# A change to a kernel

A Trainium2 kernel in raw Bass. Each change is traced through the code before it is run; then its result is given, and at the end why.

## The inputs

From the reference program:

~~~python
kernel_name = 'mk_adj_resnorm_d1_adj_r2_a04717'
_drawn_inputs = setup_inputs
def setup_inputs(seed: int=0):
    np.random.seed(seed)
    _w = jnp.asarray
    def _rec_inputs():
        import jax
        import jax.numpy as jnp
        _gk = jax.random.key(seed)
        x = -0.0005207 + 1.001 * jax.random.normal(jax.random.fold_in(_gk, 1), (8192, 128), jnp.float32)
        _w = (1.0 + jnp.arange(8192, dtype=jnp.float32)) ** (-0.5)
        _w = _w / _w.mean()
        _pij = jnp.clip(0.000244141 * _w[:, None] * _w[None, :], 0.0, 1.0)
        _a = jax.random.uniform(jax.random.fold_in(_gk, 2), (8192, 8192)) < _pij
        _a = jnp.logical_or(_a, jnp.eye(8192, dtype=bool))
        _af = _a.astype(jnp.float32)
        _af = _af * jax.random.uniform(jax.random.fold_in(_gk, 3), (8192, 8192), jnp.float32, 0.05, 1)
        adj = _af
        return (x, adj)
    x, adj = _rec_inputs()
    def _L0_gnn_setup():
        import jax, jax.numpy as jnp
        import numpy as np
        N, DIM = (8192, 128)
        def _gru_cell(x, h, W_ih, W_hh, b_ih, b_hh):
            gi = x @ W_ih.T + b_ih
            gh = h @ W_hh.T + b_hh
            i_r, i_z, i_n = jnp.split(gi, 3, axis=-1)
            h_r, h_z, h_n = jnp.split(gh, 3, axis=-1)
            r = jax.nn.sigmoid(i_r + h_r)
            z = jax.nn.sigmoid(i_z + h_z)
            n = jnp.tanh(i_n + r * h_n)
            return (1.0 - z) * n + z * h
        key = jax.random.key(seed)
        ks = jax.random.split(key, 8)
        states = jax.random.normal(ks[0], (N, DIM), dtype=jnp.float32)
        adj = jax.random.uniform(ks[1], (N, N), dtype=jnp.float32)
        s = 1.0 / np.sqrt(DIM)
        W_msg = jax.random.uniform(ks[2], (DIM, DIM), minval=-s, maxval=s, dtype=jnp.float32)
        b_msg = jax.random.uniform(ks[3], (DIM,), minval=-s, maxval=s, dtype=jnp.float32)
        W_ih = jax.random.uniform(ks[4], (3 * DIM, DIM), minval=-s, maxval=s, dtype=jnp.float32)
        W_hh = jax.random.uniform(ks[5], (3 * DIM, DIM), minval=-s, maxval=s, dtype=jnp.float32)
        b_ih = jax.random.uniform(ks[6], (3 * DIM,), minval=-s, maxval=s, dtype=jnp.float32)
        b_hh = jax.random.uniform(ks[7], (3 * DIM,), minval=-s, maxval=s, dtype=jnp.float32)
        return {'states': states, 'adj': adj, 'W_msg': W_msg, 'b_msg': b_msg, 'W_ih': W_ih, 'W_hh': W_hh, 'b_ih': b_ih, 'b_hh': b_hh}
    _L0_gnn_all = _L0_gnn_setup()
    _L0_gnn_in = {k: v for k, v in _L0_gnn_all.items() if k in ('W_msg', 'b_msg', 'W_ih', 'W_hh', 'b_ih', 'b_hh')}
    del _L0_gnn_all
    return {'x': x, 'adj': adj, 'L0_gnn_W_msg': _L0_gnn_in['W_msg'], 'L0_gnn_b_msg': _L0_gnn_in['b_msg'], 'L0_gnn_W_ih': _L0_gnn_in['W_ih'], 'L0_gnn_W_hh': _L0_gnn_in['W_hh'], 'L0_gnn_b_ih': _L0_gnn_in['b_ih'], 'L0_gnn_b_hh': _L0_gnn_in['b_hh']}
def setup_inputs(seed=0):
    import zlib
    import numpy as np
    out = dict(_drawn_inputs(seed))
    spreads = {}
    factors = {'L0_gnn_b_msg': 8.0, 'L0_gnn_b_ih': 3.106, 'L0_gnn_b_hh': 4.993}
    for name, (base, spread) in spreads.items():
        noise = np.random.default_rng([zlib.crc32(name.encode()), seed]).standard_normal(out[name].shape)
        drawn = base * np.exp(spread * noise) if base else spread * noise
        out[name] = jnp.asarray(drawn.astype(out[name].dtype))
    for name, factor in factors.items():
        out[name] = (out[name] * factor).astype(out[name].dtype)
    return out
~~~

## The kernel

This version passes the check below. Parts that the changes do not touch are left out, as marked.

~~~python
import concourse.bass as bass
from concourse import mybir
from contextlib import ExitStack
def gated_graph_layer(nc, x, adj, w_msg, b_msg, w_ih, w_hh, b_ih, b_hh, out):
    fp32 = mybir.dt.float32
    f32r = mybir.dt.float32r
    ALU = mybir.AluOpType
    ACT = mybir.ActivationFunctionType
    LANES = 32
    P = 128
    QUADS = P // LANES
    N, D = x.shape
    SPAN = N // QUADS
    BLOCKS = SPAN // LANES
    PER = 4
    SPLIT = PER - 1
    TILES = BLOCKS // PER
    ROWS = PER * P
    GROUPS = ROWS // LANES
    CHUNKS = 4
    QUARTERS = 4
    PIECES = BLOCKS // PER
    PIECES_CHUNK = PIECES // CHUNKS
    COLS = PIECES_CHUNK * PER * LANES
    RAW = 2
    RING = 4
    HALVES = 2
    CHUNK_INC = 16 * QUADS
    HALF = COLS // 2
    WARM_UP = 10
    EPS = 1e-5
    LAG = 2
    SP_BANDS = (0, 1)
    ACT_BANDS = (2, 3)
    adj_v = adj.rearrange("(t g c) (h j) -> h t c g j", t=TILES, g=GROUPS, h=QUADS)
    x_v = x.rearrange("(h b c) d -> h c b d", h=QUADS, c=LANES)
    rows_v = x.rearrange("(t p h) d -> t p h d", h=QUADS, t=TILES)
    out_v = out.rearrange("(t p h) d -> t p h d", h=QUADS, t=TILES)
    def chunk_count(t, q):
        return CHUNK_INC * (CHUNKS // RAW * t + q // RAW + (1 if q % RAW else 0))
    def x_blocks(q):
        return slice(q * BLOCKS // QUARTERS, (q + 1) * BLOCKS // QUARTERS)
    def x_tiles(q):
        return slice(q * TILES // QUARTERS, (q + 1) * TILES // QUARTERS)
    def low_by_vector(q):
        return q % 2 == 1
    def split_blocks(s):
        return PER if s % PER == PER - 1 else SPLIT
    def pool_blocks(s):
        return (SPLIT, SPLIT - 1, SPLIT, 2)[s % PER]
    def vector_blocks(s):
        return range(pool_blocks(s), split_blocks(s))
    def ve_lows(s):
        return sum(len(vector_blocks(k)) for k in range(s)) if s >= 0 else ve_lows(s + PIECES) - VE_TILE
    VE_TILE = sum(len(vector_blocks(k)) for k in range(PIECES))
    ctx = ExitStack()
    with ctx:
        def sb(name, shape, dt=fp32):
            return ctx.enter_context(nc.sbuf_tensor(name, shape, dt))
        def bank(name):
            return ctx.enter_context(nc.psum_tensor(name, [P, ROWS], fp32))
        def sem(name):
            return ctx.enter_context(nc.semaphore(name))
        raw = sb("raw", [P, RAW, GROUPS, COLS])
        turned = sb("turned", [P, RING, PER, ROWS])
        highs = [sb(f"high{k}", [P, split_blocks(PER - HALVES + k) * ROWS], f32r) for k in range(HALVES)]
        lows_of = [sb(f"low{k}", [P, split_blocks(PER - HALVES + k) * ROWS], f32r) for k in range(HALVES)]
# ... lines 68 to 72 left out
        work = sb("work", [P, 3, ROWS])
        x_stage = raw[:, RAW // 2:, :, :].rearrange("p s g c -> p (s g c)").rearrange("p (b d) -> p b d", d=D)
        x_split = x_stage.rearrange("p (t b) d -> p t (b d)", b=PER)
        agg, mixed, half_hn = (work[:, k, :] for k in range(3))
        tanh_z = half_hn
        y = mixed.rearrange("p (h d) -> p h d", d=D)
        state_high = sb("state_high", [P, ROWS], f32r)
        state_low = sb("state_low", [P, ROWS], f32r)
        msg_high, msg_low = state_high, state_low
        rows = sb("rows", [P, QUADS, D])
        stats = sb("stats", [P, QUADS, 6])
        moments = sb("moments", [P, QUADS, 2])
        rstd = sb("rstd", [P, QUADS])
        var_eps = sb("var_eps", [P, QUADS])
        four_eps = sb("four_eps", [P, QUADS])
        zero = sb("zero", [P, QUADS])
        waited = sb("waited", [P, 1])
        minus_mean = sb("minus_mean", [P, QUADS])
        shift = sb("shift", [P, QUADS])
        minus_half = sb("minus_half", [P, QUADS])
# ... lines 93 to 95 left out
        w_msg_t = sb("w_msg_t", [P, D])
        w_high = sb("w_high", [P, 6, D], f32r)
        w_low = sb("w_low", [P, 6, D], f32r)
        ident = sb("ident", [P, P])
        bias = sb("bias", [P, 7])
        half_bias = sb("half_bias", [P, 3])
        sums = (bank("ps_even"), bank("ps_odd"))
        ps_m = bank("ps_m")
        ps_h = bank("ps_h")
        ps_r = bank("ps_r")
        ps_z = bank("ps_z")
        ps_n = bank("ps_n")
        ps_high = bank("ps_high")
        W_IR, W_IZ, W_IN, W_HR, W_HZ, W_HN = range(6)
        B_MSG, B_IR, B_IZ, B_IN, B_HR, B_HZ, B_HN = range(7)
        raw_in = [sem(f"raw_in{k}") for k in range(RAW)]
        x_in = [sem(f"x_in{k}") for k in range(QUARTERS)]
        w_in = sem("w_in")
        x_whole_done = sem("x_whole_done")
        x_high_done = sem("x_high_done")
        x_low_done_ve = sem("x_low_done_ve")
        x_low_done_pool = sem("x_low_done_pool")
        half_in = [sem(f"half_in{k}") for k in range(HALVES)]
# ... lines 119 to 125 left out
        piece_used = sem("piece_used")
# ... lines 127 to 133 left out
        agg_done = sem("agg_done")
# ... lines 135 to 138 left out
        msg_mm = sem("msg_mm")
        relu_done = sem("relu_done")
        msg_high_done = sem("msg_high_done")
        msg_done = sem("msg_done")
        r_mm = sem("r_mm")
        z_mm = sem("z_mm")
        n_mm = sem("n_mm")
        hn_done = sem("hn_done")
        r_done = sem("r_done")
        z_done = sem("z_done")
        gated = sem("gated")
        cand_in = sem("cand_in")
        cand_done = sem("cand_done")
        state_scaled = sem("state_scaled")
        cand_scaled = sem("cand_scaled")
        hn_mm = sem("hn_mm")
        total_done = sem("total_done")
        sum_turned = sem("sum_turned")
        stats_done = sem("stats_done")
        moments_done = sem("moments_done")
        var_done = sem("var_done")
        rstd_done = sem("rstd_done")
        mean_done = sem("mean_done")
        shift_done = sem("shift_done")
        normed = sem("normed")
        stored = sem("stored")
        block = ctx.enter_context(nc.Block())
        @block.sync
        def _(sp):
            def load_x(q):
                for h in SP_BANDS:
                    sp.dma_start(x_stage[LANES * h:LANES * (h + 1), x_blocks(q), :],
                                 x_v[h, :, x_blocks(q), :]).then_inc(x_in[q], 16)
            def load_half(k):
                cols = slice(k * HALF, (k + 1) * HALF)
                for h in SP_BANDS:
                    sp.dma_start(raw[LANES * h:LANES * (h + 1), 0, :, cols],
                                 adj_v[h, 0, :, :, cols]).then_inc(half_in[k], 16)
            def await_split():
                sp.wait_ge(x_whole_done, QUARTERS)
                sp.wait_ge(x_high_done, 2 * QUARTERS)
                sp.wait_ge(x_low_done_ve, QUARTERS)
                sp.wait_ge(x_low_done_pool, QUARTERS)
            def load_chunk(t, q):
                slot = q % RAW
                for h in SP_BANDS:
                    sp.dma_start(raw[LANES * h:LANES * (h + 1), slot, :, :],
                                 adj_v[h, t, :, :, q * COLS:(q + 1) * COLS]).then_inc(raw_in[slot], 16)
            def next_chunk(t, q):
                sp.wait_ge(piece_turned, PIECES * t + PIECES_CHUNK * (q - RAW + 1))
                load_chunk(t, q)
            def load_rows(t):
                if not isinstance(t, int) or t:
                    sp.wait_ge(state_turned, t)
                sp.dma_start(rows[:, :, :], rows_v[t]).then_inc(rows_in, 16)
            def store(u):
                sp.wait_ge(normed, QUADS * (u + 1))
                sp.dma_start(out_v[u], y).then_inc(stored, 16)
            def store_quad(u, h):
                sp.wait_ge(normed, QUADS * u + h + 1)
                sp.dma_start(out_v[u, :, h], y[:, h, :]).then_inc(stored, 16)
            load_x(0)
            load_x(1)
            sp.dma_start(w_rows[:, 0, :], w_msg).then_inc(w_in, 16)
            sp.dma_start(w_rows[:, 1:4, :], w_ih.rearrange("(k e) d -> e k d", e=P)).then_inc(w_in, 16)
            sp.dma_start(bias_rows[1:4, :], b_ih.rearrange("(k e) -> k e", e=P)).then_inc(w_in, 16)
            load_x(2)
            load_x(3)
            load_half(0)
            load_half(1)
# ... lines 209 to 216 left out
                    load_rows(1)
            with sp.Fori(2, TILES) as t:
                for q in range(CHUNKS):
                    if q == 2:
                        store(t - 2)
                    next_chunk(t, q)
                    if q == 0:
                        load_rows(t)
            store(TILES - 2)
            for h in range(QUADS):
                store_quad(TILES - 1, h)
            sp.wait_ge(stored, 16 * (TILES - 1 + QUADS))
        @block.vector
        def _(ve):
            def split_x(q):
                ve.wait_ge(x_in[q], 16 * QUADS)
                nc.vector.tensor_copy(x_high[:, x_tiles(q), :],
                                      x_split[:, x_tiles(q), 0:SPLIT * D]).then_inc(x_high_done, 1)
                last = (q + 1) * PER - 1
                nc.vector.tensor_copy(x_high_last[:, q, :], x_split[:, last, SPLIT * D:]).then_inc(x_high_done, 1)
                nc.vector.tensor_copy(x_whole[:, q, :, :],
                                      x_split[:, last - SPLIT:last, SPLIT * D:]).then_inc(x_whole_done, 1)
                if low_by_vector(q):
                    ve.wait_ge(x_high_done, 2 * (q + 1))
                    nc.vector.tensor_tensor(x_low_last[:, q, :], x_split[:, last, SPLIT * D:],
                                            x_high_last[:, q, :].bitcast(fp32), ALU.subtract).then_inc(x_low_done_ve, 1)
                    nc.vector.tensor_tensor(x_low[:, x_tiles(q), :], x_split[:, x_tiles(q), 0:SPLIT * D],
                                            x_high[:, x_tiles(q), :].bitcast(fp32),
                                            ALU.subtract).then_inc(x_low_done_ve, 1)
            def turn(t, s, first):
                q, k = divmod(s, PIECES_CHUNK)
                if first and q == 0:
                    if k % (PIECES_CHUNK // HALVES) == 0:
                        ve.wait_ge(half_in[k // (PIECES_CHUNK // HALVES)], CHUNK_INC)
                elif k == 0:
                    ve.wait_ge(raw_in[q % RAW], chunk_count(t, q))
                if first and s == RING - 1:
                    ve.wait_ge(warmed, 1)
                if not first or s >= RING:
                    ve.wait_ge(high_used, PIECES * t + s - RING + 1)
                    ve.wait_ge(low_done, PIECES * t + s - RING + 1)
                    if vector_blocks(s - RING):
                        ve.wait_ge(ve_low_done, VE_TILE * t + ve_lows(s - RING + 1))
# ... lines 260 to 262 left out
            def subtract_low(t, s, b, first):
                done = VE_TILE * t + ve_lows(s) + b - pool_blocks(s)
                ve.wait_ge(high_copied, done + 1)
                if not first or s >= HALVES:
                    ve.wait_ge(piece_used, PIECES * t + s - HALVES + 1)
                nc.vector.tensor_tensor(lows_of[s % HALVES][:, b * ROWS:(b + 1) * ROWS], turned[:, s % RING, b, :],
                                        ps_high[:, :], ALU.subtract).then_inc(ve_low_done, 1)
            def lows(t, s, first):
                for back in range(LAG, LAG + 2):
                    k = s - back
                    if k < 0 and first:
                        continue
                    tile, piece = (t, k) if k >= 0 else (t - 1, PIECES + k)
                    for b in vector_blocks(piece):
                        if b - pool_blocks(piece) == back - LAG:
                            subtract_low(tile, piece, b, first and k >= 0)
            def early(t, s):
                if s == 15:
                    ve.wait_ge(state_high_done, t + 1)
                    nc.vector.tensor_tensor(state_low[:, :], ps_h[:, :], state_high[:, :].bitcast(fp32),
                                            ALU.subtract).then_inc(state_done, 1)
            def gru(u, s):
                if s == 6:
                    ve.wait_ge(msg_high_done, u + 1)
                    nc.vector.tensor_tensor(msg_low[:, :], ps_m[:, :], msg_high[:, :].bitcast(fp32),
                                            ALU.subtract).then_inc(msg_done, 1)
                if s == 9:
                    ve.wait_ge(r_done, u + 1)
                    if not isinstance(u, int) or u:
                        ve.wait_ge(stored, 16 * u)
                    nc.vector.scalar_tensor_tensor(mixed, ps_r[:, :], 1.0, half_hn,
                                                   ALU.add, ALU.mult).then_inc(gated, 1)
                if s == 10:
                    ve.wait_ge(gated, u + 1)
                    ve.wait_ge(n_mm, u + 1)
                    nc.vector.tensor_tensor(mixed, ps_n[:, :], mixed, ALU.add).then_inc(cand_in, 1)
                if s == 11:
                    ve.wait_ge(z_done, u + 1)
                    nc.vector.scalar_tensor_tensor(ps_h[:, :], tanh_z, 3.0, ps_h[:, :],
                                                   ALU.add, ALU.mult).then_inc(state_scaled, 1)
                    ve.wait_ge(cand_done, u + 1)
                    nc.vector.scalar_tensor_tensor(mixed, tanh_z, 1.0, ps_n[:, :],
                                                   ALU.subtract, ALU.mult).then_inc(cand_scaled, 1)
                    ve.wait_ge(state_scaled, u + 1)
                    ve.wait_ge(cand_scaled, u + 1)
                    nc.vector.tensor_tensor(mixed, ps_h[:, :], mixed, ALU.subtract).then_inc(total_done, 1)
                if s == 14:
                    ve.wait_ge(sum_turned, u + 1)
                    for h in range(QUADS):
                        nc.vector.bn_stats(stats[:, h, :], ps_m[:, h * D:(h + 1) * D]).then_inc(stats_done, 1)
                    ve.wait_ge(stats_done, QUADS * (u + 1))
                    nc.vector.tensor_copy(waited[:, :], zero[:, 0:1])
                    for h in range(QUADS):
                        nc.vector.bn_aggr(moments[:, h, :], stats[:, h, :]).then_inc(moments_done, 1)
            def prepare_weights():
                ve.wait_ge(w_done, 2)
                nc.vector.tensor_tensor(half_bias[:, 0:2], bias[:, B_IR:B_IR + 2], bias[:, B_HR:B_HR + 2],
                                        ALU.add).then_inc(bias_done, 1)
                nc.vector.tensor_copy(half_bias[:, 2:3], bias[:, B_HN:B_HN + 1]).then_inc(bias_done, 1)
                ve.wait_ge(w_high_done, 2)
                nc.vector.tensor_tensor(w_low[:, 0:3, :], ps_h[:, D:4 * D].rearrange("p (k d) -> p k d", d=D),
                                        w_high[:, 0:3, :].bitcast(fp32), ALU.subtract).then_inc(w_low_done, 1)
                nc.vector.tensor_tensor(w_low[:, 3:6, :], ps_m[:, 0:3 * D].rearrange("p (k d) -> p k d", d=D),
                                        w_high[:, 3:6, :].bitcast(fp32), ALU.subtract).then_inc(w_low_done, 1)
                ve.wait_ge(bias_done, 2)
                nc.vector.tensor_scalar(half_bias[:, :], half_bias[:, :], 0.5, None,
                                        ALU.mult).then_inc(bias_done, 1)
            nc.vector.memset(zero[:, :], 0.0).then_inc(consts_done, 1)
            nc.vector.memset(four_eps[:, :], 4 * EPS).then_inc(consts_done, 1)
            nc.vector.memset(minus_half[:, :], -0.5).then_inc(consts_done, 1)
            for q in range(QUARTERS):
                split_x(q)
# ... lines 335 to 339 left out
            with ve.Fori(1, TILES) as t:
                for s in range(PIECES):
                    turn(t, s, False)
                    lows(t, s, False)
                    gru(t - 1, s)
                    early(t, s)
            for s in range(PIECES - LAG, PIECES):
                for b in vector_blocks(s):
                    subtract_low(TILES - 1, s, b, False)
            for s in range(PIECES):
                gru(TILES - 1, s)
        @block.scalar
        def _(act):
            def load_x(q):
                for h in ACT_BANDS:
                    act.dma_start(x_stage[LANES * h:LANES * (h + 1), x_blocks(q), :],
                                  x_v[h, :, x_blocks(q), :]).then_inc(x_in[q], 16)
            def load_half(k):
                cols = slice(k * HALF, (k + 1) * HALF)
                for h in ACT_BANDS:
                    act.dma_start(raw[LANES * h:LANES * (h + 1), 0, :, cols],
                                  adj_v[h, 0, :, :, cols]).then_inc(half_in[k], 16)
            def await_split():
                act.wait_ge(x_whole_done, QUARTERS)
                act.wait_ge(x_high_done, 2 * QUARTERS)
                act.wait_ge(x_low_done_ve, QUARTERS)
                act.wait_ge(x_low_done_pool, QUARTERS)
            def load_chunk(t, q):
                slot = q % RAW
                for h in ACT_BANDS:
                    act.dma_start(raw[LANES * h:LANES * (h + 1), slot, :, :],
                                  adj_v[h, t, :, :, q * COLS:(q + 1) * COLS]).then_inc(raw_in[slot], 16)
            def next_chunk(t, s, last):
                q, k = divmod(s, PIECES_CHUNK)
                if k == PIECES_CHUNK - 1:
                    act.wait_ge(piece_turned, PIECES * t + s + 1)
                    if q + RAW < CHUNKS:
                        load_chunk(t, q + RAW)
                    elif not last:
                        load_chunk(t + 1, q + RAW - CHUNKS)
            def round_high(t, s, first):
                act.wait_ge(piece_turned, PIECES * t + s + 1)
                if not first or s >= HALVES:
                    act.wait_ge(high_used, PIECES * t + s - HALVES + 1)
                    act.wait_ge(low_done, PIECES * t + s - HALVES + 1)
                    if vector_blocks(s - HALVES):
                        act.wait_ge(high_copied, VE_TILE * t + ve_lows(s - HALVES + 1))
                n = split_blocks(s)
                nc.scalar.activation(highs[s % HALVES][:, 0:n * ROWS],
                                     turned[:, s % RING, 0:n, :].rearrange("p b r -> p (b r)"),
                                     ACT.Copy).then_inc(high_done, 1)
            def copy_high(t, s, b, first):
                done = VE_TILE * t + ve_lows(s) + b - pool_blocks(s)
                act.wait_ge(high_done, PIECES * t + s + 1)
                if not first or ve_lows(s) + b - pool_blocks(s):
                    act.wait_ge(ve_low_done, done)
                nc.scalar.activation(ps_high[:, :], highs[s % HALVES][:, b * ROWS:(b + 1) * ROWS].bitcast(fp32),
                                     ACT.Copy).then_inc(high_copied, 1)
            def copy_highs(t, s, first):
                for back in range(2):
                    k = s - back
                    if k < 0 and first:
                        continue
                    tile, piece = (t, k) if k >= 0 else (t - 1, PIECES + k)
                    for b in vector_blocks(piece):
                        if b - pool_blocks(piece) == back:
                            copy_high(tile, piece, b, first and k >= 0)
            def early(t, s):
                if s == 13:
                    act.wait_ge(state_turned, t + 1)
                    nc.scalar.activation(state_high[:, :], ps_h[:, :], ACT.Copy).then_inc(state_high_done, 1)
            def gru(u, s, odd):
                if s == 2:
                    copy_agg(u, odd)
                    act.wait_ge(hn_mm, u + 1)
                    if not isinstance(u, int) or u:
                        act.wait_ge(cand_scaled, u)
                    nc.scalar.activation(half_hn, ps_n[:, :], ACT.Identity, bias=half_bias[:, 2:3],
                                         scale=0.5).then_inc(hn_done, 1)
                if s == 4:
                    act.wait_ge(msg_mm, u + 1)
                    nc.scalar.activation(ps_m[:, :], ps_m[:, :], ACT.Relu,
                                         bias=bias[:, B_MSG:B_MSG + 1]).then_inc(relu_done, 1)
                    act.wait_ge(relu_done, u + 1)
                    nc.scalar.activation(msg_high[:, :], ps_m[:, :], ACT.Copy).then_inc(msg_high_done, 1)
                if s == 7:
                    act.wait_ge(r_mm, u + 1)
                    nc.scalar.activation(ps_r[:, :], ps_r[:, :], ACT.Tanh, bias=half_bias[:, 0:1],
                                         scale=0.5).then_inc(r_done, 1)
                if s == 9:
                    act.wait_ge(z_mm, u + 1)
                    act.wait_ge(gated, u + 1)
                    nc.scalar.activation(tanh_z, ps_z[:, :], ACT.Tanh, bias=half_bias[:, 1:2],
                                         scale=0.5).then_inc(z_done, 1)
                    act.wait_ge(cand_in, u + 1)
                    nc.scalar.activation(ps_n[:, :], mixed, ACT.Tanh,
                                         bias=bias[:, B_IN:B_IN + 1]).then_inc(cand_done, 1)
                if s == 15:
                    act.wait_ge(shift_done, u + 1)
                    for h in range(QUADS):
                        nc.scalar.activation(y[:, h, :], ps_m[:, h * D:(h + 1) * D], ACT.Identity,
                                             bias=shift[:, h:h + 1], scale=rstd[:, h:h + 1]).then_inc(normed, 1)
            def copy_agg(u, odd):
                act.wait_ge(piece_used, PIECES * (u + 1))
                if not isinstance(u, int) or u:
                    act.wait_ge(msg_mm, u)
                nc.scalar.activation(agg, sums[odd][:, :], ACT.Copy).then_inc(agg_done, 1)
            load_x(0)
            load_x(1)
            act.dma_start(bias_rows[0:1, :], b_msg.rearrange("(k e) -> k e", k=1)).then_inc(w_in, 16)
            act.dma_start(w_rows[:, 4:7, :], w_hh.rearrange("(k e) d -> e k d", e=P)).then_inc(w_in, 16)
            act.dma_start(bias_rows[4:7, :], b_hh.rearrange("(k e) -> k e", e=P)).then_inc(w_in, 16)
# ... lines 452 to 456 left out
            nc.scalar.activation(w_high[:, 0:3, :].rearrange("p k d -> p (k d)"), ps_h[:, D:4 * D],
                                 ACT.Copy).then_inc(w_high_done, 1)
            nc.scalar.activation(w_high[:, 3:6, :].rearrange("p k d -> p (k d)"), ps_m[:, 0:3 * D],
                                 ACT.Copy).then_inc(w_high_done, 1)
            nc.scalar.activation(w_msg_t[:, :], ps_h[:, 0:D], ACT.Copy).then_inc(w_done, 1)
            nc.scalar.activation(bias[:, :], ps_m[:, 3 * D:3 * D + 7], ACT.Copy).then_inc(w_done, 1)
            await_split()
            load_chunk(0, 1)
# ... lines 465 to 478 left out
                        gru(t - 1, s, 1 - odd)
                        early(t, s)
            for s in range(PIECES):
                next_chunk(TILES - 1, s, True)
                round_high(TILES - 1, s, False)
                copy_highs(TILES - 1, s, False)
                gru(TILES - 2, s, 0)
                early(TILES - 1, s)
            copy_high(TILES - 1, PIECES - 1, PER - 1, False)
            for s in range(PIECES):
                gru(TILES - 1, s, 1)
        @block.gpsimd
        def _(pool):
            nc.gpsimd.memset(ident[:, :], 0.0).then_inc(ident_done, 1)
            pool.wait_ge(ident_done, 1)
            nc.gpsimd.affine_select(out=ident[:, :], in_=ident[:, :], compare_op=ALU.not_equal, fill=1.0, base=0,
                                    pattern=[[-1, P]], channel_multiplier=1).then_inc(ident_done, 1)
            def subtract_low(t, s, first):
                pool.wait_ge(high_done, PIECES * t + s + 1)
                if not first or s >= HALVES:
                    pool.wait_ge(piece_used, PIECES * t + s - HALVES + 1)
                n = pool_blocks(s) * ROWS
                nc.gpsimd.tensor_tensor(lows_of[s % HALVES][:, 0:n],
                                        turned[:, s % RING, :, :].rearrange("p b r -> p (b r)")[:, 0:n],
                                        highs[s % HALVES][:, 0:n].bitcast(fp32),
                                        ALU.subtract).then_inc(low_done, 1)
            def split_low(q):
                last = (q + 1) * PER - 1
                pool.wait_ge(x_high_done, 2 * (q + 1))
                nc.gpsimd.tensor_tensor(x_low_last[:, q, :], x_split[:, last, SPLIT * D:],
                                        x_high_last[:, q, :].bitcast(fp32), ALU.subtract).then_inc(x_low_done_pool, 1)
                nc.gpsimd.tensor_tensor(x_low[:, x_tiles(q), :], x_split[:, x_tiles(q), 0:SPLIT * D],
                                        x_high[:, x_tiles(q), :].bitcast(fp32),
                                        ALU.subtract).then_inc(x_low_done_pool, 1)
            def gru(u, s):
                if s == 13:
                    pool.wait_ge(moments_done, QUADS * (u + 1))
                    nc.gpsimd.tensor_tensor(var_eps[:, :], moments[:, :, 1], four_eps[:, :],
                                            ALU.add).then_inc(var_done, 1)
                    nc.gpsimd.tensor_tensor(minus_mean[:, :], zero[:, :], moments[:, :, 0],
                                            ALU.subtract).then_inc(mean_done, 1)
                    pool.wait_ge(var_done, u + 1)
                    nc.gpsimd.tensor_tensor(rstd[:, :], var_eps[:, :], minus_half[:, :],
                                            ALU.pow).then_inc(rstd_done, 1)
                    pool.wait_ge(rstd_done, u + 1)
                    pool.wait_ge(mean_done, u + 1)
                    nc.gpsimd.tensor_tensor(shift[:, :], minus_mean[:, :], rstd[:, :],
                                            ALU.mult).then_inc(shift_done, 1)
            for q in range(QUARTERS):
                if not low_by_vector(q):
                    split_low(q)
            pool.wait_ge(consts_done, 3)
            for s in range(PIECES):
                subtract_low(0, s, True)
            with pool.Fori(1, TILES) as t:
                for s in range(PIECES):
                    subtract_low(t, s, False)
                    gru(t - 1, s)
            for s in range(PIECES):
                gru(TILES - 1, s)
        @block.tensor
        def _(pe):
            def x_block(blocks, last, s, b):
                return last[:, s // PER, :] if b == SPLIT else blocks[:, s, b * D:(b + 1) * D]
            def products(t, s, odd, first):
                ps = sums[odd]
                if s == 0 and not first:
                    pe.wait_ge(agg_done, t - 1)
                if first and s % QUARTERS == 0:
                    q = s // QUARTERS
                    pe.wait_ge(x_whole_done, q + 1)
                    pe.wait_ge(x_high_done, 2 * (q + 1))
                    if low_by_vector(q):
                        pe.wait_ge(x_low_done_ve, 2 * (q // 2 + 1))
                    else:
                        pe.wait_ge(x_low_done_pool, 2 * (q // 2 + 1))
                start = s == 0
                if split_blocks(s) == SPLIT:
                    pe.wait_ge(piece_turned, PIECES * t + s + 1)
                    nc.tensor.matmul(ps[:, :], x_whole[:, s // PER, s % PER, :], turned[:, s % RING, SPLIT, :],
                                     start=start, stop=False)
                pe.wait_ge(high_done, PIECES * t + s + 1)
                for b in range(split_blocks(s)):
                    rhs = highs[s % HALVES][:, b * ROWS:(b + 1) * ROWS]
                    nc.tensor.matmul(ps[:, :], x_block(x_low, x_low_last, s, b), rhs, start=False, stop=False)
                    last = nc.tensor.matmul(ps[:, :], x_block(x_high, x_high_last, s, b), rhs, start=False, stop=False)
                last.then_inc(high_used, 1)
            def low_products(t, s, odd):
                ps = sums[odd]
                stop = s == PIECES - 1
                n = split_blocks(s)
                pe.wait_ge(low_done, PIECES * t + s + 1)
                for b in range(n):
                    if b in vector_blocks(s):
                        pe.wait_ge(ve_low_done, VE_TILE * t + ve_lows(s) + b - pool_blocks(s) + 1)
                    last = nc.tensor.matmul(ps[:, :], x_block(x_high, x_high_last, s, b),
                                            lows_of[s % HALVES][:, b * ROWS:(b + 1) * ROWS],
                                            start=False, stop=stop and b == n - 1)
                last.then_inc(piece_used, 1)
            def in_halves(ps, w, high_half, low_half, start, stop):
                nc.tensor.matmul(ps[:, :], w_low[:, w, :], high_half[:, :], start=start, stop=False)
                nc.tensor.matmul(ps[:, :], w_high[:, w, :], low_half[:, :], start=False, stop=False)
                return nc.tensor.matmul(ps[:, :], w_high[:, w, :], high_half[:, :], start=False, stop=stop)
            def early(t, s):
                if s == 10:
                    pe.wait_ge(rows_in, 16 * (t + 1))
                    if not isinstance(t, int) or t:
                        pe.wait_ge(state_done, t)
                        pe.wait_ge(total_done, t)
                    for h in range(QUADS):
                        cols = ps_h[:, :].rearrange("d (p h) -> d h p", h=QUADS)[:, h, :]
                        last = nc.tensor.transpose(cols, rows[:, h, :], ident[:, :])
                    last.then_inc(state_turned, 1)
                if s == 14:
                    pe.wait_ge(state_done, t + 1)
                    if not isinstance(t, int) or t:
                        pe.wait_ge(gated, t)
                    in_halves(ps_r, W_HR, state_high, state_low, True, False)
                if s == 15:
                    if not isinstance(t, int) or t:
                        pe.wait_ge(z_done, t)
                    in_halves(ps_z, W_HZ, state_high, state_low, True, False)
            def gru(u, s):
                if s == 0:
                    if not isinstance(u, int) or u:
                        pe.wait_ge(cand_scaled, u)
                    in_halves(ps_n, W_HN, state_high, state_low, True, True).then_inc(hn_mm, 1)
                if s == 2:
                    pe.wait_ge(agg_done, u + 1)
                    if not isinstance(u, int) or u:
                        pe.wait_ge(normed, QUADS * u)
                    nc.tensor.matmul(ps_m[:, :], w_msg_t[:, :], agg, start=True, stop=True).then_inc(msg_mm, 1)
                if s == 5:
                    pe.wait_ge(msg_done, u + 1)
                    in_halves(ps_r, W_IR, msg_high, msg_low, False, True).then_inc(r_mm, 1)
                if s == 6:
                    in_halves(ps_z, W_IZ, msg_high, msg_low, False, True).then_inc(z_mm, 1)
                    pe.wait_ge(hn_done, u + 1)
                    in_halves(ps_n, W_IN, msg_high, msg_low, True, True).then_inc(n_mm, 1)
                if s == 11:
                    pe.wait_ge(total_done, u + 1)
                    for h in range(QUADS):
                        cols = mixed.rearrange("d (p h) -> d h p", h=QUADS)[:, h, :]
                        last = nc.tensor.transpose(ps_m[:, h * P:(h + 1) * P], cols, ident[:, :])
                    last.then_inc(sum_turned, 1)
            pe.wait_ge(ident_done, 2)
            pe.wait_ge(w_in, 16 * 6)
            for k in range(7):
                dst = ps_h[:, k * D:(k + 1) * D] if k < 4 else ps_m[:, (k - 4) * D:(k - 3) * D]
                last = nc.tensor.transpose(dst, w_rows[:, k, :], ident[:, :])
            nc.tensor.transpose(ps_m[:, 3 * D:3 * D + 7], bias_rows, ident[0:7, 0:7]).then_inc(w_turned, 1)
            for _k in range(WARM_UP):
                last = nc.tensor.matmul(ps_z[:, :], ident[:, :],
                                        w_rows[:, 0:PER, :].rearrange("p k d -> p (k d)"), start=True, stop=True)
            last.then_inc(warmed, 1)
            for s in range(PIECES):
                products(0, s, 0, True)
                if s:
                    low_products(0, s - 1, 0)
                if s == 8:
                    pe.wait_ge(w_done, 2)
                    pe.wait_ge(w_high_done, 2)
                    pe.wait_ge(w_low_done, 2)
                early(0, s)
            def tile(t, odd):
                for s in range(PIECES):
                    products(t, s, odd, False)
                    low_products(t - 1, PIECES - 1, 1 - odd) if s == 0 else low_products(t, s - 1, odd)
                    gru(t - 1, s)
                    early(t, s)
            with pe.Fori(1, TILES - 2, 2) as pair:
                tile(pair, 1)
                tile(pair + 1, 0)
            tile(TILES - 1, 1)
            low_products(TILES - 1, PIECES - 1, 1)
            for s in range(PIECES):
                gru(TILES - 1, s)
_INS = ["x", "adj", "L0_gnn_W_msg", "L0_gnn_b_msg", "L0_gnn_W_ih", "L0_gnn_W_hh", "L0_gnn_b_ih", "L0_gnn_b_hh"]
def kernel(**inputs):
    import numpy as _np
    import concourse.bacc as _bacc
    from concourse import mybir as _mybir
    from concourse.bass_utils import run_bass_kernel_spmd as _run
    nc = _bacc.Bacc("TRN2", target_bir_lowering=False, num_devices=1)
    arrays, args = {}, []
    for name in _INS:
        a = _np.ascontiguousarray(inputs[name])
        arrays[f"in_{name}"] = a
        args.append(nc.dram_tensor(f"in_{name}", a.shape, _mybir.dt.from_np(a.dtype), kind="ExternalInput").ap())
    out = nc.dram_tensor("out", inputs["x"].shape, _mybir.dt.float32, kind="ExternalOutput").ap()
    gated_graph_layer(nc, *args, out)
    r = _run(nc, [arrays], core_ids=[0])
    return r.results[0]["out"]
~~~

## The check

Each version is built for the chip and then run in the instruction-level simulator with its race detector on. The run must end, and the outputs must be finite and agree with the reference within bounds. A version can fail by a data race, a semaphore race, a deadlock, NaN or inf, wrong values, a read of memory that it has not written, or a refusal by the build. The simulator fills memory that was never written with NaN and refuses most reads of bytes that still belong to an earlier tile.

## Change 1, to the kernel above

~~~diff
--- before.py
+++ after.py
@@ -30,6 +30,12 @@
     WARM_UP = 10
     EPS = 1e-5
     LAG = 2
+    LAST = TILES - 1
+    WIDTH = ROWS // HALVES
+    KEEP_MSG = 6
+    KEEP_SUM = 8
+    VE_QUADS = (0, 1)
+    ACT_QUADS = (2, 3)
     SP_BANDS = (0, 1)
     ACT_BANDS = (2, 3)
     adj_v = adj.rearrange("(t g c) (h j) -> h t c g j", t=TILES, g=GROUPS, h=QUADS)
@@ -38,6 +44,10 @@
     out_v = out.rearrange("(t p h) d -> t p h d", h=QUADS, t=TILES)
     def chunk_count(t, q):
         return CHUNK_INC * (CHUNKS // RAW * t + q // RAW + (1 if q % RAW else 0))
+    def end_quad(h):
+        return end_rows[h // 2][:, h * D:(h + 1) * D]
+    def part(c):
+        return slice(c * WIDTH, (c + 1) * WIDTH)
     def x_blocks(q):
         return slice(q * BLOCKS // QUARTERS, (q + 1) * BLOCKS // QUARTERS)
     def x_tiles(q):
@@ -79,6 +89,8 @@
         state_high = sb("state_high", [P, ROWS], f32r)
         state_low = sb("state_low", [P, ROWS], f32r)
         msg_high, msg_low = state_high, state_low
+        end_high, end_low = highs[0][:, 0:ROWS], lows_of[0][:, 0:ROWS]
+        end_r, end_n, end_z = (turned[:, 0, k, :] for k in range(3))
         rows = sb("rows", [P, QUADS, D])
         stats = sb("stats", [P, QUADS, 6])
         moments = sb("moments", [P, QUADS, 2])
@@ -106,6 +118,8 @@
         ps_z = bank("ps_z")
         ps_n = bank("ps_n")
         ps_high = bank("ps_high")
+        end_msg = (ps_m, ps_high)
+        end_rows = (ps_m, ps_z)
         W_IR, W_IZ, W_IN, W_HR, W_HZ, W_HN = range(6)
         B_MSG, B_IR, B_IZ, B_IN, B_HR, B_HZ, B_HN = range(7)
         raw_in = [sem(f"raw_in{k}") for k in range(RAW)]
@@ -161,6 +175,7 @@
         mean_done = sem("mean_done")
         shift_done = sem("shift_done")
         normed = sem("normed")
+        normed_ve = sem("normed_ve")
         stored = sem("stored")
         block = ctx.enter_context(nc.Block())
         @block.sync
@@ -194,9 +209,12 @@
             def store(u):
                 sp.wait_ge(normed, QUADS * (u + 1))
                 sp.dma_start(out_v[u], y).then_inc(stored, 16)
-            def store_quad(u, h):
-                sp.wait_ge(normed, QUADS * u + h + 1)
-                sp.dma_start(out_v[u, :, h], y[:, h, :]).then_inc(stored, 16)
+            def store_quads():
+                for k in range(len(VE_QUADS)):
+                    sp.wait_ge(normed_ve, k + 1)
+                    sp.dma_start(out_v[LAST, :, VE_QUADS[k]], y[:, VE_QUADS[k], :]).then_inc(stored, 16)
+                    sp.wait_ge(normed, QUADS * LAST + k + 1)
+                    sp.dma_start(out_v[LAST, :, ACT_QUADS[k]], y[:, ACT_QUADS[k], :]).then_inc(stored, 16)
             load_x(0)
             load_x(1)
             sp.dma_start(w_rows[:, 0, :], w_msg).then_inc(w_in, 16)
@@ -223,8 +241,7 @@
                     if q == 0:
                         load_rows(t)
             store(TILES - 2)
-            for h in range(QUADS):
-                store_quad(TILES - 1, h)
+            store_quads()
             sp.wait_ge(stored, 16 * (TILES - 1 + QUADS))
         @block.vector
         def _(ve):
@@ -314,6 +331,53 @@
                     nc.vector.tensor_copy(waited[:, :], zero[:, 0:1])
                     for h in range(QUADS):
                         nc.vector.bn_aggr(moments[:, h, :], stats[:, h, :]).then_inc(moments_done, 1)
+            def last_gru():
+                for c in range(HALVES):
+                    ve.wait_ge(msg_mm, TILES + c)
+                    nc.vector.tensor_scalar(agg[:, part(c)], end_msg[c][:, part(c)], bias[:, B_MSG:B_MSG + 1], 0.0,
+                                            ALU.add, ALU.max).then_inc(relu_done, 1)
+                for c in range(HALVES):
+                    ve.wait_ge(relu_done, TILES + c)
+                    ve.wait_ge(msg_high_done, TILES + c)
+                    nc.vector.tensor_tensor(end_low[:, part(c)], agg[:, part(c)], end_high[:, part(c)].bitcast(fp32),
+                                            ALU.subtract).then_inc(msg_done, 1)
+                ve.wait_ge(stored, 16 * LAST)
+                ve.wait_ge(hn_done, TILES)
+                for c in range(HALVES):
+                    ve.wait_ge(r_done, TILES + c)
+                    nc.vector.scalar_tensor_tensor(mixed[:, part(c)], end_r[:, part(c)], 1.0, half_hn[:, part(c)],
+                                                   ALU.add, ALU.mult).then_inc(gated, 1)
+                for c in range(HALVES):
+                    ve.wait_ge(n_mm, TILES)
+                    ve.wait_ge(gated, TILES + c)
+                    nc.vector.tensor_tensor(mixed[:, part(c)], ps_n[:, part(c)], mixed[:, part(c)],
+                                            ALU.add).then_inc(cand_in, 1)
+                for c in range(HALVES):
+                    ve.wait_ge(z_done, TILES + c)
+                    nc.vector.scalar_tensor_tensor(ps_h[:, part(c)], end_z[:, part(c)], 3.0, ps_h[:, part(c)],
+                                                   ALU.add, ALU.mult).then_inc(state_scaled, 1)
+                for c in range(HALVES):
+                    ve.wait_ge(cand_done, TILES + c)
+                    nc.vector.scalar_tensor_tensor(mixed[:, part(c)], end_z[:, part(c)], 1.0, end_n[:, part(c)],
+                                                   ALU.subtract, ALU.mult).then_inc(cand_scaled, 1)
+                for c in range(HALVES):
+                    ve.wait_ge(state_scaled, TILES + c)
+                    ve.wait_ge(cand_scaled, TILES + c)
+                    nc.vector.tensor_tensor(mixed[:, part(c)], ps_h[:, part(c)], mixed[:, part(c)],
+                                            ALU.subtract).then_inc(total_done, 1)
+                for h in range(QUADS):
+                    if h % 2 == 0:
+                        ve.wait_ge(sum_turned, TILES + h // 2)
+                    nc.vector.bn_stats(stats[:, h, :], end_quad(h)).then_inc(stats_done, 1)
+                ve.wait_ge(stats_done, QUADS * TILES)
+                nc.vector.tensor_copy(waited[:, :], zero[:, 0:1])
+                for h in range(QUADS):
+                    nc.vector.bn_aggr(moments[:, h, :], stats[:, h, :]).then_inc(moments_done, 1)
+                ve.wait_ge(moments_done, QUADS * TILES)
+                ve.wait_ge(rstd_done, TILES)
+                for h in VE_QUADS:
+                    nc.vector.tensor_scalar(y[:, h, :], end_quad(h), moments[:, h, 0:1], rstd[:, h:h + 1],
+                                            ALU.subtract, ALU.mult).then_inc(normed_ve, 1)
             def prepare_weights():
                 ve.wait_ge(w_done, 2)
                 nc.vector.tensor_tensor(half_bias[:, 0:2], bias[:, B_IR:B_IR + 2], bias[:, B_HR:B_HR + 2],
@@ -346,8 +410,7 @@
             for s in range(PIECES - LAG, PIECES):
                 for b in vector_blocks(s):
                     subtract_low(TILES - 1, s, b, False)
-            for s in range(PIECES):
-                gru(TILES - 1, s)
+            last_gru()
         @block.scalar
         def _(act):
             def load_x(q):
@@ -439,6 +502,34 @@
                     for h in range(QUADS):
                         nc.scalar.activation(y[:, h, :], ps_m[:, h * D:(h + 1) * D], ACT.Identity,
                                              bias=shift[:, h:h + 1], scale=rstd[:, h:h + 1]).then_inc(normed, 1)
+            def last_gru():
+                act.wait_ge(piece_used, PIECES * TILES)
+                act.wait_ge(msg_mm, LAST)
+                for c in range(HALVES):
+                    nc.scalar.activation(agg[:, part(c)], sums[1][:, part(c)], ACT.Copy).then_inc(agg_done, 1)
+                for c in range(HALVES):
+                    act.wait_ge(relu_done, TILES + c)
+                    nc.scalar.activation(end_high[:, part(c)], agg[:, part(c)], ACT.Copy).then_inc(msg_high_done, 1)
+                act.wait_ge(hn_mm, TILES)
+                act.wait_ge(cand_scaled, LAST)
+                nc.scalar.activation(half_hn, ps_n[:, :], ACT.Identity, bias=half_bias[:, 2:3],
+                                     scale=0.5).then_inc(hn_done, 1)
+                act.wait_ge(r_mm, TILES)
+                for c in range(HALVES):
+                    nc.scalar.activation(end_r[:, part(c)], ps_r[:, part(c)], ACT.Tanh, bias=half_bias[:, 0:1],
+                                         scale=0.5).then_inc(r_done, 1)
+                act.wait_ge(z_mm, TILES)
+                for c in range(HALVES):
+                    nc.scalar.activation(end_z[:, part(c)], ps_z[:, part(c)], ACT.Tanh, bias=half_bias[:, 1:2],
+                                         scale=0.5).then_inc(z_done, 1)
+                for c in range(HALVES):
+                    act.wait_ge(cand_in, TILES + c)
+                    nc.scalar.activation(end_n[:, part(c)], mixed[:, part(c)], ACT.Tanh,
+                                         bias=bias[:, B_IN:B_IN + 1]).then_inc(cand_done, 1)
+                act.wait_ge(shift_done, TILES)
+                for h in ACT_QUADS:
+                    nc.scalar.activation(y[:, h, :], end_quad(h), ACT.Identity,
+                                         bias=shift[:, h:h + 1], scale=rstd[:, h:h + 1]).then_inc(normed, 1)
             def copy_agg(u, odd):
                 act.wait_ge(piece_used, PIECES * (u + 1))
                 if not isinstance(u, int) or u:
@@ -485,8 +576,7 @@
                 gru(TILES - 2, s, 0)
                 early(TILES - 1, s)
             copy_high(TILES - 1, PIECES - 1, PER - 1, False)
-            for s in range(PIECES):
-                gru(TILES - 1, s, 1)
+            last_gru()
         @block.gpsimd
         def _(pool):
             nc.gpsimd.memset(ident[:, :], 0.0).then_inc(ident_done, 1)
@@ -524,6 +614,19 @@
                     pool.wait_ge(mean_done, u + 1)
                     nc.gpsimd.tensor_tensor(shift[:, :], minus_mean[:, :], rstd[:, :],
                                             ALU.mult).then_inc(shift_done, 1)
+            def last_norm():
+                pool.wait_ge(moments_done, QUADS * TILES)
+                nc.gpsimd.tensor_tensor(var_eps[:, :], moments[:, :, 1], four_eps[:, :],
+                                        ALU.add).then_inc(var_done, 1)
+                pool.wait_ge(var_done, TILES)
+                nc.gpsimd.tensor_tensor(rstd[:, :], var_eps[:, :], minus_half[:, :],
+                                        ALU.pow).then_inc(rstd_done, 1)
+                nc.gpsimd.tensor_tensor(minus_mean[:, :], zero[:, :], moments[:, :, 0],
+                                        ALU.subtract).then_inc(mean_done, 1)
+                pool.wait_ge(rstd_done, TILES)
+                pool.wait_ge(mean_done, TILES)
+                nc.gpsimd.tensor_tensor(shift[:, :], minus_mean[:, :], rstd[:, :],
+                                        ALU.mult).then_inc(shift_done, 1)
             for q in range(QUARTERS):
                 if not low_by_vector(q):
                     split_low(q)
@@ -534,8 +637,7 @@
                 for s in range(PIECES):
                     subtract_low(t, s, False)
                     gru(t - 1, s)
-            for s in range(PIECES):
-                gru(TILES - 1, s)
+            last_norm()
         @block.tensor
         def _(pe):
             def x_block(blocks, last, s, b):
@@ -621,6 +723,31 @@
                         cols = mixed.rearrange("d (p h) -> d h p", h=QUADS)[:, h, :]
                         last = nc.tensor.transpose(ps_m[:, h * P:(h + 1) * P], cols, ident[:, :])
                     last.then_inc(sum_turned, 1)
+            def keep_busy(n):
+                for _k in range(n):
+                    nc.tensor.matmul(ps_high[:, :], w_high[:, W_HN, :], state_high[:, :], start=True, stop=True)
+            def last_gru():
+                pe.wait_ge(normed, QUADS * LAST)
+                for c in range(HALVES):
+                    pe.wait_ge(agg_done, TILES + c)
+                    nc.tensor.matmul(end_msg[c][:, part(c)], w_msg_t[:, :], agg[:, part(c)],
+                                     start=True, stop=True).then_inc(msg_mm, 1)
+                pe.wait_ge(cand_scaled, LAST)
+                in_halves(ps_n, W_HN, state_high, state_low, True, True).then_inc(hn_mm, 1)
+                pe.wait_ge(relu_done, TILES + 1)
+                keep_busy(KEEP_MSG)
+                pe.wait_ge(msg_done, TILES + 1)
+                in_halves(ps_r, W_IR, end_high, end_low, False, True).then_inc(r_mm, 1)
+                in_halves(ps_z, W_IZ, end_high, end_low, False, True).then_inc(z_mm, 1)
+                pe.wait_ge(hn_done, TILES)
+                in_halves(ps_n, W_IN, end_high, end_low, True, True).then_inc(n_mm, 1)
+                keep_busy(KEEP_SUM)
+                pe.wait_ge(total_done, TILES + 1)
+                for h in range(QUADS):
+                    cols = mixed.rearrange("d (p h) -> d h p", h=QUADS)[:, h, :]
+                    last = nc.tensor.transpose(end_quad(h), cols, ident[:, :])
+                    if h % 2 == 1:
+                        last.then_inc(sum_turned, 1)
             pe.wait_ge(ident_done, 2)
             pe.wait_ge(w_in, 16 * 6)
             for k in range(7):
@@ -651,8 +778,7 @@
                 tile(pair + 1, 0)
             tile(TILES - 1, 1)
             low_products(TILES - 1, PIECES - 1, 1)
-            for s in range(PIECES):
-                gru(TILES - 1, s)
+            last_gru()
 _INS = ["x", "adj", "L0_gnn_W_msg", "L0_gnn_b_msg", "L0_gnn_W_ih", "L0_gnn_W_hh", "L0_gnn_b_ih", "L0_gnn_b_hh"]
 def kernel(**inputs):
     import numpy as _np
~~~

### Trace

1. The hunks, in order.
- Constants: `LAST`=15, `WIDTH`=256, `KEEP_MSG`=6, `KEEP_SUM`=8, `VE_QUADS`, `ACT_QUADS`.
- `end_quad(h)` and `part(c)`: quads 0,1 in `ps_m` columns 0-255, quads 2,3 in `ps_z` columns 256-511; parts are 0-255 and 256-511.
- Aliases: `end_high`/`end_low` in `highs[0]`/`lows_of[0]`; `end_r`, `end_n`, `end_z` in `turned` slot 0, blocks 0-2.
- `end_msg`=(`ps_m`,`ps_high`), `end_rows`=(`ps_m`,`ps_z`); semaphore `normed_ve`.
- sync: `store_quads` replaces four `store_quad`.
- vector, scalar, tensor: `last_gru` replaces the final `gru(TILES - 1, s)` loop. gpsimd: `last_norm`. tensor also gains `keep_busy`.

2. Sizes. `TILES`=16, `PIECES`=16, `ROWS`=512. `highs[0]` is `split_blocks(2)`=3 blocks, so columns 0-511 exist; `turned` has 4 slots of 4 blocks. No SBUF or PSUM tensor is added, so space is unchanged. One semaphore is added. The names in `end_quad` are bound before it is first called.

3. Aliased bytes: can an old reader still be live? `end_high` is first written by scalar after `relu_done` 16. That follows `msg_mm` 16, which follows `agg_done` 16, which scalar issues after `piece_used` 256. The 256th increment is on the last matmul of `low_products(TILES - 1, PIECES - 1, 1)`, behind waits on `low_done` 256 and on the last `ve_low_done`. So the pool and vector subtractions are over, and the Trainium skill states that matmuls complete in program order, so the products are over too. `copy_high` reads of `highs` end before the vector subtraction that consumes them. `end_low` is written later still. `turned` slot 0 last held piece 12, whose readers (scalar's `round_high`, pool's `subtract_low` and tensor's matmul on block 3) are over too; `end_r` is written after `r_mm` 16. All three aliases close on `act.wait_ge(piece_used, PIECES * TILES)`.

4. `agg` and the message. Scalar waits `msg_mm` 15, the last reader of the old `agg`, and writes two halves: `agg_done` 15 becomes 16, 17. Tensor waits 16 and 17 for its two matmuls, after `pe.wait_ge(normed, QUADS * LAST)` (60), when scalar's reads of `ps_m` for tile 14 are over. Half 1 goes to `ps_high`; its last vector read precedes `piece_used` 256. Vector overwrites `agg` part c after `msg_mm` 16+c, so the matmul that read that part is done. Could vector read `ps_m` while tensor writes the same bank for half 1? No, half 1 is in `ps_high`, a different bank. The fused add and max with 0.0 give the same relu as before, from one PSUM input and a `[P, 1]` bias.

5. `relu_done` changes its incrementing engine from scalar to vector. Is that a semaphore race? Scalar gives 15 increments in tiles 0-14. Vector's first comes after `msg_mm` 16, behind tensor's wait on `normed` 60, which scalar issues after its 15th `relu_done` was waited. The increments are ordered. Scalar waits 16+c and vector waits 16+c with `msg_high_done` 16+c; both start at 15. `msg_done` reaches 17, tensor waits 17.

6. `keep_busy` writes all of `ps_high` with `start=True`. The message half there must already be read. `pe.wait_ge(relu_done, TILES + 1)` waits for 17, that is both vector reads. Afterwards no printed code reads `ps_high`, so the second batch of eight is harmless. Its operands: is `state_high` still written? `msg_high` is the same tensor, but the last message now goes to `end_high`; the last write is `early(15, 13)`, which precedes `state_done` 16 that tensor waited. Operands are f32r on both sides, as in `in_halves`.

7. Accumulations. `ps_r` and `ps_z` were started by `early(15, 14)` and `early(15, 15)` with the state products; the new calls pass `False, True` and add to them. No matmul with `start=True` touches those banks in between. `ps_n` first holds the W_HN product, after `cand_scaled` 15; scalar copies it to `half_hn` (`hn_done` 16); tensor waits that before restarting `ps_n` with W_IN. `half_hn` shares bytes with the old `tanh_z`, whose last vector read is `cand_scaled` 15, which scalar waits. The new z goes to `end_z`, so it may precede `gated` without destroying `half_hn`.

8. Gate chain on vector, c=0 then 1. `gated` waits `stored` 240 (15 stores of 16, the last by `store(TILES - 2)`), `hn_done` 16 and `r_done` 16+c. `cand_in` waits `n_mm` 16 and `gated` 16+c. Scalar reads `mixed` part c after `cand_in` 16+c; vector overwrites it after `cand_done` 16+c. `state_scaled` waits `z_done` 16+c. The total waits both of its inputs, 16+c. Each counter began at 15. While vector works on `ps_n` and `ps_h`, scalar reads `ps_r` or `ps_z`, and tensor writes `ps_high`: no common bank. The formula (z+3)·h − (z−1)·n is the one of the old `s == 11`, with `end_n` in place of `ps_n`.

9. Transposes. Tensor waits `total_done` 17, since each strided `cols` covers both parts. Quads 0,1 overwrite `ps_m`; the message was read before `relu_done` 17. Quads 2,3 overwrite `ps_z`, whose scalar reads precede `z_done` 17 and so the total. `sum_turned` goes 15 to 16 after quad 1 and to 17 after quad 3; vector waits 16 at h=0 and 17 at h=2. While vector reads `ps_m`, tensor writes `ps_z`: again different banks.

10. Normalisation. `stats_done` and `moments_done` reach 64. Pool raises `var_done`, `rstd_done`, `mean_done`, `shift_done` to 16, with its own waits before each dependent read. Could it overwrite tile 14's `rstd` or `minus_mean` while they are read? `moments_done` 64 descends from `normed` 60, so no. Vector waits `moments_done` 64 and `rstd_done` 16, then computes (x − mean)·rstd for quads 0,1; both pointer scalars are fp32. Scalar waits `shift_done` 16 for quads 2,3. Vector reads `ps_m`, scalar `ps_z`; their `y` columns are disjoint, and the transposes' reads of `mixed` ended at `sum_turned` 17.

11. Stores. The waits are `normed_ve` 1, `normed` 61, `normed_ve` 2, `normed` 62, each reachable: 60+2 from scalar. Quads stored are 0, 2, 1, 3. `stored` ends at 240+64=304, and the final wait is 16·(15+4)=304. No remaining wait asks for `normed` 64.

12. Deadlock. Order by hand: scalar copies `agg`; tensor does the messages and W_HN; vector relu; scalar high halves, then hn; vector lows; tensor r, z, then n after `hn_done` 16; scalar r, z; vector gates and cand_in; scalar tanh; vector total. Scalar's hn comes before its `r_mm` wait and needs only `hn_mm` 16, issued before tensor waits on relu. No cycle. Pool needs only vector; vector's final wait needs pool's `rstd_done`, which does not need vector again.

13. The omitted lines of `turn` and the set-up are unchanged; nothing found depends on them. The riskiest access is `keep_busy` writing the whole `ps_high` bank where half the message sits, closed by `pe.wait_ge(relu_done, TILES + 1)`. No fault was found, so the forecast is that the check passes.

Verdict before the run: it passes the check (chance of passing: 88 in 100).

### Result

The version passed the check. It also gave the right result on a Trainium2 chip.

## Why change 1 passed

A near version failed with a data race:

~~~text
PsumBankConflict: PSUM bank conflict (core 0): DVE READ(ps_m) and the earlier PE WRITE(ps_m) both use PSUM bank 2, partitions 0-31, and nothing orders them: the earlier instruction is PE instruction #3123 and engine DVE is only synchronized with PE instructions through #3122.
Prior Instruction I-2764 :  PE Matmult wait:S[agg_done]>=17 out=[dt.float32@ps_m_set+256:[[512, 128], [1, 256]]] in=[dt.float32@work_set+256:[[1536, 128], [1, 256]], dt.float32@w_msg_t_set:[[128, 128], [1, 128]]] start_tensor_calc=True stop_tensor_calc=True tile_size=(128, 128) tile_position=(0, 0)  update:S[msg_mm]++1
[cut]
~~~

From that version to this one (the hunks that bear on the fault; 9 others are left out):

~~~diff
--- before.py
+++ after.py
@@ -117,4 +119,6 @@
         ps_n = bank("ps_n")
         ps_high = bank("ps_high")
+        end_msg = (ps_m, ps_high)
+        end_rows = (ps_m, ps_z)
         W_IR, W_IZ, W_IN, W_HR, W_HZ, W_HN = range(6)
         B_MSG, B_IR, B_IZ, B_IN, B_HR, B_HZ, B_HN = range(7)
@@ -331,6 +335,7 @@
                 for c in range(HALVES):
                     ve.wait_ge(msg_mm, TILES + c)
-                    nc.vector.tensor_scalar(agg[:, part(c)], ps_m[:, part(c)], bias[:, B_MSG:B_MSG + 1], 0.0,
+                    nc.vector.tensor_scalar(agg[:, part(c)], end_msg[c][:, part(c)], bias[:, B_MSG:B_MSG + 1], 0.0,
                                             ALU.add, ALU.max).then_inc(relu_done, 1)
+                for c in range(HALVES):
                     ve.wait_ge(relu_done, TILES + c)
                     ve.wait_ge(msg_high_done, TILES + c)
@@ -503,7 +509,6 @@
                     nc.scalar.activation(agg[:, part(c)], sums[1][:, part(c)], ACT.Copy).then_inc(agg_done, 1)
                 for c in range(HALVES):
-                    act.wait_ge(msg_mm, TILES + c)
-                    nc.scalar.activation(end_high[:, part(c)], ps_m[:, part(c)], ACT.Relu,
-                                         bias=bias[:, B_MSG:B_MSG + 1]).then_inc(msg_high_done, 1)
+                    act.wait_ge(relu_done, TILES + c)
+                    nc.scalar.activation(end_high[:, part(c)], agg[:, part(c)], ACT.Copy).then_inc(msg_high_done, 1)
                 act.wait_ge(hn_mm, TILES)
                 act.wait_ge(cand_scaled, LAST)
@@ -726,8 +731,9 @@
                 for c in range(HALVES):
                     pe.wait_ge(agg_done, TILES + c)
-                    nc.tensor.matmul(ps_m[:, part(c)], w_msg_t[:, :], agg[:, part(c)],
+                    nc.tensor.matmul(end_msg[c][:, part(c)], w_msg_t[:, :], agg[:, part(c)],
                                      start=True, stop=True).then_inc(msg_mm, 1)
                 pe.wait_ge(cand_scaled, LAST)
                 in_halves(ps_n, W_HN, state_high, state_low, True, True).then_inc(hn_mm, 1)
+                pe.wait_ge(relu_done, TILES + 1)
                 keep_busy(KEEP_MSG)
                 pe.wait_ge(msg_done, TILES + 1)
~~~

The likeliest place to break was the last tile's message, computed in two halves so that vector can start on half 0 while tensor still makes half 1. `end_msg = (ps_m, ps_high)` keeps it right: the second matmul writes `ps_high`, while vector, released by `ve.wait_ge(msg_mm, TILES + c)` at 16, reads `ps_m`.

The near version wrote both halves to `ps_m[:, part(c)]`. Its message names the write: wait `agg_done` >= 17, output at `ps_m_set+256`, instruction #3123. The vector read is synchronized only through #3122, likely the half-0 matmul. The columns differ, but the bank and partitions 0-31 are the same. The message supplies the rule that fails it, and the Trainium skill's PSUM page agrees: two engines on one bank and quadrant collide even at disjoint columns.

Scalar's own reads of `ps_m` after `msg_mm` are gone too; it now copies `agg` after `relu_done`. Putting half 1 in `ps_high` needs one more guard, because `keep_busy` overwrites that bank: `pe.wait_ge(relu_done, TILES + 1)` holds it back until both halves are read. The near version lacked that wait, but its half 1 was in `ps_m`; no run shown puts half 1 in `ps_high` without it. The chip's right result is reported separately from the simulator's pass.

The trace in hindsight. The forecast was right, and step 4 decided it: it asked whether vector reads `ps_m` while tensor writes the same bank, and closed on `ps_high`. Step 6 closed the reuse of that bank.

Step 12 is false in "needs only `hn_mm` 16": the scalar copy also stands behind `act.wait_ge(cand_scaled, LAST)`, value 15, and behind the two `relu_done` waits, 16 and 17. None of these needs that copy, so no cycle follows.

The fifteen earlier `relu_done` increments in step 5 rest partly on scalar loop lines left out. The clean run settles that no deadlock or semaphore race was met in the version as run.

To carry over. When a step on a PSUM tensor is split by columns so that a second engine starts on the first half, check that the half still being written lies in another bank, and that later writers of that bank wait for its reader.
